# A change to a kernel

A Trainium2 kernel in raw Bass. Each change is traced through the code before it is run; then its result is given, and at the end why.

## The inputs

From the reference program:

~~~python
kernel_name = 'mk_conv_seq_d2_conv_nchw256_r2_4aa511'
~~~

The reference program's inputs, by name, type and shape:

~~~text
x: float32 [4, 128, 32, 32]
L0_conv_g_w: float32 [64, 128]
L0_conv_g_b: float32 [64]
L0_conv_theta_w: float32 [64, 128]
L0_conv_theta_b: float32 [64]
L0_conv_phi_w: float32 [64, 128]
L0_conv_phi_b: float32 [64]
L0_conv_out_w: float32 [128, 64]
L0_conv_out_b: float32 [128]
L1_conv_theta_w: float32 [128, 128]
L1_conv_theta_b: float32 [128]
L1_conv_phi_w: float32 [128, 128]
L1_conv_phi_b: float32 [128]
L1_conv_conv1_w: float32 [128, 128]
L1_conv_conv1_b: float32 [128]
~~~

## The kernel

This version passes the check below. Lines that stand in the diff are not repeated here, as marked.

~~~python
from contextlib import ExitStack
import concourse.bass as bass
from concourse import mybir
F32 = mybir.dt.float32
F32R = mybir.dt.float32r
ALU = mybir.AluOpType
ACT = mybir.ActivationFunctionType
AX = mybir.AxisListType
IMAGES = 4
C = 128
CI = 64
PIX = 1024
TILE = 128
TILES = PIX // TILE
BANK = 512
GROUPS = PIX // BANK
GT = TILES // GROUPS
PIECES = 4
CHUNKS_PER_PIECE = TILES // PIECES
W_PG, W_T, W_P, W_C = 0, C, 2 * C, 3 * C
B_T, B_P, B_C, B_O = 4 * C, 4 * C + 1, 4 * C + 2, 4 * C + 3
W_COLS = 4 * C + 4
I_T, I_O, I_TB = 0, C, 2 * C
I_COLS = 2 * C + 1
def build(nc, x, weights, inner, pg_bias, out):
    with ExitStack() as ctx:
        def sb(name, shape, dt=F32):
            return ctx.enter_context(nc.sbuf_tensor(name, shape, dt))
        def sem(name):
            return ctx.enter_context(nc.semaphore(name))
        w = sb("w", [C, W_COLS])
        wi = sb("wi", [CI, I_COLS])
# ... lines 33 to 58 stand in the diff
        numer = ctx.enter_context(nc.psum_tensor("numer", [C, BANK], F32))
        small = ctx.enter_context(nc.psum_tensor("small", [C, BANK], F32))
        S_SLOT = [0, 1, 1, 1, 0, 0, 0, 1]
# ... lines 62 to 84 stand in the diff
                image(b, True, True)
            image(IMAGES - 1, True, False)
        @block.sync
        def _(sp):
            sp.dma_start(X[:, :], x[0]).then_inc(x_loaded, 16)
            sp.dma_start(wi[:, :], inner).then_inc(w_loaded, 16)
            def load(b):
                sp.wait_ge(z_ready, b)
                sp.dma_start(X[:, :], x[b]).then_inc(x_loaded, 16)
# ... lines 94 to 100 stand in the diff
                store(b)
            store(IMAGES - 2)
            store(IMAGES - 1)
            for g in range(GROUPS):
                sp.wait_ge(stored[g], 16 * IMAGES)
        @block.tensor
        def _(pe):
            def phi_g(b):
                pe.wait_ge(x_loaded, (b + 1) * 16)
                for j in range(TILES):
                    mm = nc.tensor.matmul(ring[:, PG_SLOT, j * C:(j + 1) * C], X[:, j * TILE:(j + 1) * TILE],
                                          w[:, W_PG:W_PG + C], start=True, stop=True)
                mm.then_inc(pg_ready, 1)
            def inner_product(b):
                pe.wait_ge(pg_copied, b + 1)
                for j in range(TILES):
                    mm = nc.tensor.matmul(ring[0:CI, M_SLOT, 0:CI], pgT[:, j, CI:C], pgT[:, j, 0:CI],
                                          start=(j == 0), stop=(j == TILES - 1))
                mm.then_inc(m_ready, 1)
            def out_times_inner(b):
                pe.wait_ge(m_copied, b + 1)
                nc.tensor.matmul(small[:, 0:C], MT[:, :], wi[:, I_O:I_O + C],
                                 start=True, stop=True).then_inc(r_ready, 1)
            def fold(b):
                pe.wait_ge(r_copied, b + 1)
# ... lines 126 to 135 stand in the diff
                for j in range(TILES):
                    mm = nc.tensor.matmul(ring[:, V_SLOT, j * C:(j + 1) * C], Z[:, j * TILE:(j + 1) * TILE],
# ... lines 138 to 153 stand in the diff
                    mm = nc.tensor.transpose(turned[:, j * TILE:(j + 1) * TILE],
                                             P[:, t % 2, j * TILE:(j + 1) * TILE], identity[:, :])
                mm.then_inc(turned_ready, 1)
            def attend(b, g, i, first=False):
                if i == 0:
                    pe.wait_ge(turned_lo, b * TILES + (g + 1) * GT)
# ... lines 160 to 178 stand in the diff
            pe.wait_ge(pad_ready, 1)
# ... lines 180 to 273 stand in the diff
                                     scale=1.0 / PIX).then_inc(m_copied, 1)
# ... lines 275 to 302 stand in the diff
            def high_turned(b, t, has_prev):
                g, k = divmod(t, GT)
                if has_prev and k == 0:
                    act.wait_ge(pieces_done, (b - 1) * PIECES * GROUPS + (g + 1) * PIECES)
                act.wait_ge(turned_ready, b * TILES + t + 1)
# ... lines 308 to 383 stand in the diff
                nc.vector.tensor_tensor(PT_lo[:, g, :, k * TILE:(k + 1) * TILE],
# ... lines 385 to 399 stand in the diff
            nc.vector.tensor_scalar(phi_b[:, :], w[:, B_P:B_P + 1], float(C) ** -0.5, None,
# ... lines 401 to 438 stand in the diff
            nc.gpsimd.memset(identity[:, :], 0.0).then_inc(identity_ready, 1)
            pool.wait_ge(identity_ready, 1)
# ... lines 441 to 471 stand in the diff
    import numpy as np
    import concourse.bacc as bacc
    from concourse.bass_utils import run_bass_kernel_spmd
    n, c, h, wd = x.shape
    arrays = {
        "x_dram": np.ascontiguousarray(x.reshape(n, c, h * wd)),
        "weights_dram": np.concatenate(
            [L0_conv_phi_w.T, L0_conv_g_w.T, L1_conv_theta_w.T, L1_conv_phi_w.T, L1_conv_conv1_w.T,
             L1_conv_theta_b[:, None], L1_conv_phi_b[:, None], L1_conv_conv1_b[:, None],
             L0_conv_out_b[:, None]], axis=1),
        "inner_dram": np.concatenate([L0_conv_theta_w, L0_conv_out_w.T, L0_conv_theta_b[:, None]], axis=1),
        "pg_bias_dram": np.concatenate([L0_conv_phi_b, L0_conv_g_b])[None, :],
    }
    nc = bacc.Bacc("TRN2", target_bir_lowering=False, num_devices=1)
    args = [nc.dram_tensor(name, a.shape, mybir.dt.from_np(a.dtype), kind="ExternalInput").ap()
            for name, a in arrays.items()]
    args.append(nc.dram_tensor("out_dram", (n, c, h * wd), F32, kind="ExternalOutput").ap())
    build(nc, *args)
    r = run_bass_kernel_spmd(nc, [arrays], core_ids=[0])
    return r.results[0]["out_dram"].reshape(n, c, h, wd)
~~~

## The check

Each version is built for the chip and then run in the instruction-level simulator with its race detector on. The run must end, and the outputs must be finite and agree with the reference within bounds. A version can fail by a data race, a semaphore race, a deadlock, NaN or inf, wrong values, a read of memory that it has not written, or a refusal by the build. The simulator fills memory that was never written with NaN and refuses most reads of bytes that still belong to an earlier tile.

## Change 1, to the kernel above

~~~diff
--- before.py
+++ after.py
@@ -33,26 +33,30 @@
         pg_b = sb("pg_b", [C, C])
         phi_w = sb("phi_w", [C, C])
         phi_b = sb("phi_b", [C, 1])
+        T_w_hi, T_w_lo = sb("T_w_hi", [C, C], F32R), sb("T_w_lo", [C, C], F32R)
+        phi_w_hi, phi_w_lo = sb("phi_w_hi", [C, C], F32R), sb("phi_w_lo", [C, C], F32R)
         identity = sb("identity", [C, C])
+        table = sb("table", [C, 1])
         X = sb("X", [C, PIX])
+        X_hi, X_lo = sb("X_hi", [C, PIX], F32R), sb("X_lo", [C, PIX], F32R)
         pgT = sb("pgT", [C, TILES, C])
         MT = sb("MT", [CI, C])
         R = sb("R", [CI, C])
         AT = sb("AT", [C, C])
+        AT_hi, AT_lo = sb("AT_hi", [C, C], F32R), sb("AT_lo", [C, C], F32R)
         d = sb("d", [C, 1])
         Z = sb("Z", [C, PIX])
+        Z_hi, Z_lo = sb("Z_hi", [C, PIX], F32R), sb("Z_lo", [C, PIX], F32R)
         Zres = sb("Zres", [C, PIX])
         T_hi, T_lo = sb("T_hi", [C, PIX], F32R), sb("T_lo", [C, PIX], F32R)
         Phi_hi, Phi_lo = sb("Phi_hi", [C, PIX], F32R), sb("Phi_lo", [C, PIX], F32R)
-        V_hi, V_lo = sb("V_hi", [C, TILES, C], F32R), sb("V_lo", [C, TILES, C], F32R)
+        V_hi, V_lo = sb("V_hi", [C, TILES * C], F32R), sb("V_lo", [C, TILES * C], F32R)
         negmax = sb("negmax", [C, TILES])
         den = sb("den", [C, TILES])
         rden = sb("rden", [C, TILES])
         P = sb("P", [C, 2, PIX])
         PT_hi = sb("PT_hi", [C, GROUPS, TILES, BANK], F32R)
         PT_lo = sb("PT_lo", [C, GROUPS, TILES, BANK], F32R)
-        rdenB = sb("rdenB", [C, BANK])
-        scaled = sb("scaled", [C, GROUPS, BANK])
         result = sb("result", [C, GROUPS, BANK])
         ring = ctx.enter_context(nc.psum_tensor("ring", [C, 2, PIX], F32))
         turned = ctx.enter_context(nc.psum_tensor("turned", [C, PIX], F32))
@@ -62,23 +66,26 @@
         PG_SLOT, M_SLOT, V_SLOT, AX_SLOT, T_SLOT, PHI_SLOT = 0, 0, 1, 1, 0, 1
         w_loaded = sem("w_loaded")
         x_loaded = sem("x_loaded")
-        identity_ready, pad_ready = sem("identity_ready"), sem("pad_ready")
-        phi_w_ready = sem("phi_w_ready")
+        identity_ready, pad_ready, table_ready = sem("identity_ready"), sem("pad_ready"), sem("table_ready")
+        phi_w_ready, w_hi, w_lo = sem("phi_w_ready"), sem("w_hi"), sem("w_lo")
         pg_ready, pg_copied = sem("pg_ready"), sem("pg_copied")
         m_ready, m_copied = sem("m_ready"), sem("m_copied")
         r_ready, r_copied = sem("r_ready"), sem("r_copied")
         a_ready, a_copied = sem("a_ready"), sem("a_copied")
+        x_hi, x_lo, a_lo, z_hi, z_lo = (sem(n) for n in ("x_hi", "x_lo", "a_lo", "z_hi", "z_lo"))
         ax_ready, z_ready, zres_ready = sem("ax_ready"), sem("z_ready"), sem("zres_ready")
         t_ready, t_hi, t_lo = sem("t_ready"), sem("t_hi"), sem("t_lo")
         phi_ready, phi_hi, phi_lo = sem("phi_ready"), sem("phi_hi"), sem("phi_lo")
+        half = {n: sem("half_" + n) for n in ("ax", "z", "t", "t_hi", "t_lo", "phi", "phi_hi", "phi_lo")}
         v_ready, v_hi, v_lo = sem("v_ready"), sem("v_hi"), sem("v_lo")
         scores_ready, max_ready, probs_ready = sem("scores_ready"), sem("max_ready"), sem("probs_ready")
+        rden_ready, probs_normed = sem("rden_ready"), sem("probs_normed")
         turned_ready, turned_hi, turned_lo = sem("turned_ready"), sem("turned_hi"), sem("turned_lo")
-        pieces_done = sem("pieces_done")
-        rden_ready, rden_spread, rden_copied = sem("rden_ready"), sem("rden_spread"), sem("rden_copied")
-        scaled_ready, result_ready = sem("scaled_ready"), sem("result_ready")
+        pieces_done, result_ready = sem("pieces_done"), sem("result_ready")
         stored = [sem(f"stored{g}") for g in range(GROUPS)]
         block = ctx.enter_context(nc.Block())
+        def columns(h):
+            return slice(h * BANK, (h + 1) * BANK)
         def over_images(eng, image):
             image(0, False, True)
             with eng.Fori(1, IMAGES - 1) as b:
@@ -94,7 +101,7 @@
             def store(b):
                 for g in range(GROUPS):
                     sp.wait_ge(result_ready, b * GROUPS + g + 1)
-                    sp.dma_start(out[b, :, g * BANK:(g + 1) * BANK], result[:, g, :]).then_inc(stored[g], 16)
+                    sp.dma_start(out[b, :, columns(g)], result[:, g, :]).then_inc(stored[g], 16)
             load(1)
             with sp.Fori(0, IMAGES - 2) as b:
                 load(b + 2)
@@ -126,10 +133,15 @@
                 nc.tensor.matmul(small[:, 0:C], wi[:, I_T:I_T + C], R[:, :], start=True, stop=True)
                 nc.tensor.matmul(small[:, C:C + 1], R[:, :], wi[:, I_TB:I_TB + 1],
                                  start=True, stop=True).then_inc(a_ready, 1)
-            def conv(slot, weight, source, done):
-                for h in range(GROUPS):
-                    mm = nc.tensor.matmul(ring[:, slot, h * BANK:(h + 1) * BANK], weight,
-                                          source[:, h * BANK:(h + 1) * BANK], start=True, stop=True)
+            def conv_half(slot, weight, source, h, done):
+                nc.tensor.matmul(ring[:, slot, columns(h)], weight, source[:, columns(h)],
+                                 start=True, stop=True).then_inc(done, 1)
+            def three_passes(slot, lefts, rights, done):
+                (left_hi, left_lo), (right_hi, right_lo) = lefts, rights
+                for n, (left, right) in enumerate(((left_hi, right_hi), (left_hi, right_lo), (left_lo, right_hi))):
+                    for h in range(GROUPS):
+                        mm = nc.tensor.matmul(ring[:, slot, columns(h)], left, right[:, columns(h)],
+                                              start=(n == 0), stop=(n == 2))
                 mm.then_inc(done, 1)
             def values(b):
                 pe.wait_ge(probs_ready, b * TILES + 4)
@@ -138,16 +150,10 @@
                                           w[:, W_C:W_C + C], start=True, stop=True)
                 mm.then_inc(v_ready, 1)
             def scores(t):
-                slot = S_SLOT[t]
                 rows = slice(t * TILE, (t + 1) * TILE)
-                for n, (left, right) in enumerate(((T_hi, Phi_hi), (T_hi, Phi_lo), (T_lo, Phi_hi))):
-                    for h in range(GROUPS):
-                        cols = slice(h * BANK, (h + 1) * BANK)
-                        mm = nc.tensor.matmul(ring[:, slot, cols], left[:, rows], right[:, cols],
-                                              start=(n == 0), stop=(n == 2))
-                mm.then_inc(scores_ready, 1)
+                three_passes(S_SLOT[t], (T_hi[:, rows], T_lo[:, rows]), (Phi_hi, Phi_lo), scores_ready)
             def turn(b, t, first=False):
-                pe.wait_ge(probs_ready, b * TILES + t + 1)
+                pe.wait_ge(probs_normed, b * TILES + t + 1)
                 if not first:
                     pe.wait_ge(turned_lo, b * TILES + t)
                 for j in range(TILES):
@@ -160,19 +166,13 @@
                     if g == 0:
                         pe.wait_ge(v_lo, b + 1)
                     if not first:
-                        pe.wait_ge(scaled_ready, b * GROUPS + g)
+                        pe.wait_ge(result_ready, b * GROUPS + g)
                 for j in range(i * CHUNKS_PER_PIECE, (i + 1) * CHUNKS_PER_PIECE):
+                    chunk = slice(j * C, (j + 1) * C)
                     for n, (left, right) in enumerate(((V_hi, PT_hi), (V_hi, PT_lo), (V_lo, PT_hi))):
-                        mm = nc.tensor.matmul(numer[:, :], left[:, j, :], right[:, g, j, :],
+                        mm = nc.tensor.matmul(numer[:, :], left[:, chunk], right[:, g, j, :],
                                               start=(j == 0 and n == 0), stop=(j == TILES - 1 and n == 2))
                 mm.then_inc(pieces_done, 1)
-            def spread(b, g):
-                pe.wait_ge(rden_ready, b * GROUPS + g + 1)
-                for k in range(GT):
-                    t = g * GT + k
-                    mm = nc.tensor.transpose(small[:, k * TILE:(k + 1) * TILE],
-                                             rden[:, t:t + 1].broadcast_to([C, TILE]), identity[:, :])
-                mm.then_inc(rden_spread, 1)
             pe.wait_ge(w_loaded, 16 * 3)
             phi_g(0)
             inner_product(0)
@@ -180,94 +180,93 @@
             out_times_inner(0)
             fold(0)
             pe.wait_ge(a_copied, 1)
-            conv(AX_SLOT, AT[:, :], X, ax_ready)
-            pe.wait_ge(z_ready, 1)
-            conv(T_SLOT, w[:, W_T:W_T + C], Z, t_ready)
+            for h in range(GROUPS):
+                conv_half(AX_SLOT, AT[:, :], X, h, half["ax"])
             pe.wait_ge(phi_w_ready, 2)
-            conv(PHI_SLOT, phi_w[:, :], Z, phi_ready)
+            for h in range(GROUPS):
+                if h == 0:
+                    pe.wait_ge(half["z"], 1)
+                else:
+                    pe.wait_ge(z_ready, 1)
+                conv_half(T_SLOT, w[:, W_T:W_T + C], Z, h, half["t"])
+                conv_half(PHI_SLOT, phi_w[:, :], Z, h, half["phi"])
             pe.wait_ge(identity_ready, 2)
             def image(b, has_prev, has_next):
                 if has_prev:
+                    attend(b - 1, 0, 3)
                     turn(b - 1, 7)
-                    attend(b - 1, 0, 3)
-                    pe.wait_ge(a_copied, b + 1)
-                    spread(b - 1, 0)
                 pe.wait_ge(t_lo, b + 1)
                 pe.wait_ge(phi_lo, b + 1)
                 scores(0)
                 scores(1)
+                if has_prev:
+                    attend(b - 1, 1, 0)
                 turn(b, 0, first=not has_prev)
-                if has_prev:
-                    attend(b - 1, 1, 0)
                 if has_next:
                     phi_g(b + 1)
                 pe.wait_ge(probs_ready, b * TILES + 2)
                 scores(2)
+                if has_prev:
+                    attend(b - 1, 1, 1)
                 turn(b, 1)
-                if has_prev:
-                    attend(b - 1, 1, 1)
                 if has_next:
                     inner_product(b + 1)
                 pe.wait_ge(probs_ready, b * TILES + 3)
                 scores(3)
+                if has_prev:
+                    attend(b - 1, 1, 2)
                 turn(b, 2)
-                if has_prev:
-                    attend(b - 1, 1, 2)
-                    pe.wait_ge(rden_copied, (b - 1) * GROUPS + 1)
-                if has_next:
+                if has_next:
+                    pe.wait_ge(a_copied, b + 1)
                     out_times_inner(b + 1)
-                if has_next:
                     pe.wait_ge(m_copied, b + 2)
                 scores(4)
+                if has_prev:
+                    attend(b - 1, 1, 3)
                 turn(b, 3)
-                if has_prev:
-                    attend(b - 1, 1, 3)
-                    if has_next:
-                        pe.wait_ge(r_copied, b + 2)
-                    spread(b - 1, 1)
                 values(b)
                 if has_next:
-                    if has_prev:
-                        pe.wait_ge(rden_copied, (b - 1) * GROUPS + 2)
                     fold(b + 1)
                 pe.wait_ge(probs_ready, b * TILES + 5)
                 scores(5)
+                attend(b, 0, 0, first=not has_prev)
                 turn(b, 4)
-                attend(b, 0, 0, first=not has_prev)
-                if has_next:
-                    pe.wait_ge(a_copied, b + 2)
+                if has_next:
+                    pe.wait_ge(x_lo, b + 1)
+                    pe.wait_ge(a_lo, b + 1)
                     pe.wait_ge(v_lo, b + 1)
-                    conv(AX_SLOT, AT[:, :], X, ax_ready)
+                    three_passes(AX_SLOT, (AT_hi[:, :], AT_lo[:, :]), (X_hi, X_lo), ax_ready)
                 pe.wait_ge(probs_ready, b * TILES + 6)
                 scores(6)
+                attend(b, 0, 1)
                 turn(b, 5)
-                attend(b, 0, 1)
                 if has_next:
                     pe.wait_ge(z_ready, b + 2)
                 else:
                     pe.wait_ge(v_lo, b + 1)
                 scores(7)
+                if has_next:
+                    pe.wait_ge(w_lo, 2)
+                    pe.wait_ge(z_lo, b + 1)
+                    pe.wait_ge(probs_ready, b * TILES + 7)
+                    three_passes(T_SLOT, (T_w_hi[:, :], T_w_lo[:, :]), (Z_hi, Z_lo), t_ready)
+                attend(b, 0, 2)
                 turn(b, 6)
                 if has_next:
-                    conv(T_SLOT, w[:, W_T:W_T + C], Z, t_ready)
-                attend(b, 0, 2)
-                if has_next:
                     pe.wait_ge(probs_ready, b * TILES + 8)
-                    conv(PHI_SLOT, phi_w[:, :], Z, phi_ready)
+                    three_passes(PHI_SLOT, (phi_w_hi[:, :], phi_w_lo[:, :]), (Z_hi, Z_lo), phi_ready)
             over_images(pe, image)
             last = IMAGES - 1
+            attend(last, 0, 3)
             turn(last, 7)
-            attend(last, 0, 3)
-            pe.wait_ge(rden_copied, last * GROUPS)
-            spread(last, 0)
             for i in range(PIECES):
                 attend(last, 1, i)
-            pe.wait_ge(rden_copied, last * GROUPS + 1)
-            spread(last, 1)
         @block.scalar
         def _(act):
             act.dma_start(w[:, :], weights).then_inc(w_loaded, 16)
             act.dma_start(pg_b[:, :], pg_bias.broadcast_to([C, C])).then_inc(w_loaded, 16)
+            act.wait_ge(table_ready, 1)
+            nc.scalar.activation(table[:, :], table[:, :], ACT.Exp)
             def copy_m(b):
                 act.wait_ge(m_ready, b + 1)
                 nc.scalar.activation(MT[:, 0:CI], ring[0:CI, M_SLOT, 0:CI], ACT.Copy,
@@ -275,28 +274,35 @@
             def copy_r(b):
                 act.wait_ge(r_ready, b + 1)
                 nc.scalar.activation(R[:, :], small[0:CI, 0:C], ACT.Copy).then_inc(r_copied, 1)
-            def copy_a(b):
+            def copy_a(b, to):
                 act.wait_ge(a_ready, b + 1)
                 nc.scalar.activation(d[:, :], small[:, C:C + 1], ACT.Identity, bias=w[:, B_O:B_O + 1])
-                nc.scalar.activation(AT[:, :], small[:, 0:C], ACT.Copy).then_inc(a_copied, 1)
-            def high(t_or_phi, slot, ready, bias, done, b):
-                act.wait_ge(ready, b + 1)
-                nc.scalar.activation(t_or_phi[:, :], ring[:, slot, :], ACT.Identity, bias=bias).then_inc(done, 1)
+                nc.scalar.activation(to[:, :], small[:, 0:C], ACT.Copy).then_inc(a_copied, 1)
+            def high_x(b):
+                act.wait_ge(x_loaded, (b + 1) * 16)
+                act.wait_ge(ax_ready, b)
+                nc.scalar.activation(X_hi[:, :], X[:, :], ACT.Copy).then_inc(x_hi, 1)
+            def high_z(b):
+                act.wait_ge(z_ready, b + 1)
+                act.wait_ge(phi_ready, b)
+                nc.scalar.activation(Z_hi[:, :], Z[:, :], ACT.Copy).then_inc(z_hi, 1)
+            def high(hi, slot, bias, cols, done):
+                nc.scalar.activation(hi[:, cols], ring[:, slot, cols], ACT.Identity, bias=bias).then_inc(done, 1)
             def high_t(b):
-                high(T_hi, T_SLOT, t_ready, w[:, B_T:B_T + 1], t_hi, b)
+                act.wait_ge(t_ready, b + 1)
+                act.wait_ge(scores_ready, b * TILES)
+                high(T_hi, T_SLOT, w[:, B_T:B_T + 1], slice(0, PIX), t_hi)
             def high_phi(b):
-                high(Phi_hi, PHI_SLOT, phi_ready, phi_b[:, :], phi_hi, b)
+                act.wait_ge(phi_ready, b + 1)
+                high(Phi_hi, PHI_SLOT, phi_b[:, :], slice(0, PIX), phi_hi)
             def high_v(b, has_prev):
                 if has_prev:
                     act.wait_ge(pieces_done, b * PIECES * GROUPS)
                 act.wait_ge(v_ready, b + 1)
-                nc.scalar.activation(V_hi[:, :, :].rearrange("p j c -> p (j c)"), ring[:, V_SLOT, :],
-                                     ACT.Copy).then_inc(v_hi, 1)
+                nc.scalar.activation(V_hi[:, :], ring[:, V_SLOT, :], ACT.Copy).then_inc(v_hi, 1)
             def exps(b, t, has_prev):
                 if t >= 2 or has_prev:
                     act.wait_ge(turned_ready, b * TILES + t - 1)
-                if has_prev and t % GT == 0:
-                    act.wait_ge(rden_ready, (b - 1) * GROUPS + t // GT + 1)
                 act.wait_ge(max_ready, b * TILES + t + 1)
                 nc.scalar.activation(P[:, t % 2, :], ring[:, S_SLOT[t], :], ACT.Exp, bias=negmax[:, t:t + 1],
                                      accum_out=den[:, t:t + 1]).then_inc(probs_ready, 1)
@@ -308,76 +314,97 @@
                 nc.scalar.activation(PT_hi[:, g, :, k * TILE:(k + 1) * TILE],
                                      turned[:, :].rearrange("p (j r) -> p j r", j=TILES),
                                      ACT.Copy).then_inc(turned_hi, 1)
-            def copy_rden(b, g):
-                act.wait_ge(rden_spread, b * GROUPS + g + 1)
-                if g > 0 or not isinstance(b, int) or b > 0:
-                    act.wait_ge(scaled_ready, b * GROUPS + g)
-                nc.scalar.activation(rdenB[:, :], small[:, :], ACT.Copy).then_inc(rden_copied, 1)
             act.wait_ge(w_loaded, 16 * 3)
             copy_m(0)
             copy_r(0)
-            copy_a(0)
-            high_t(0)
+            copy_a(0, AT)
             act.wait_ge(phi_w_ready, 2)
-            high_phi(0)
+            for h in range(GROUPS):
+                act.wait_ge(half["t"], h + 1)
+                high(T_hi, T_SLOT, w[:, B_T:B_T + 1], columns(h), half["t_hi"])
+                act.wait_ge(half["phi"], h + 1)
+                high(Phi_hi, PHI_SLOT, phi_b[:, :], columns(h), half["phi_hi"])
             def image(b, has_prev, has_next):
-                for t in range(TILES):
-                    if t == 0:
+                if has_prev:
+                    high_turned(b - 1, 7, False)
+                exps(b, 0, has_prev)
+                for t in range(1, TILES):
+                    if t == TILES - 1 and has_next:
+                        exps(b, t, has_prev)
+                        high_t(b + 1)
+                        high_turned(b, t - 1, has_prev)
+                        high_phi(b + 1)
+                        break
+                    high_turned(b, t - 1, has_prev)
+                    exps(b, t, has_prev)
+                    if not has_next:
+                        if t == 4:
+                            high_v(b, has_prev)
+                        continue
+                    if t == 1:
+                        if not has_prev:
+                            nc.scalar.activation(T_w_hi[:, :], w[:, W_T:W_T + C], ACT.Copy).then_inc(w_hi, 1)
+                            nc.scalar.activation(phi_w_hi[:, :], phi_w[:, :], ACT.Copy).then_inc(w_hi, 1)
+                    if t == 2:
+                        copy_m(b + 1)
+                    if t == 3:
+                        copy_r(b + 1)
                         if has_prev:
-                            high_turned(b - 1, 7, False)
-                            copy_rden(b - 1, 0)
-                    else:
-                        high_turned(b, t - 1, has_prev)
-                    exps(b, t, has_prev)
-                    if t == 2 and has_next:
-                        copy_m(b + 1)
-                    if t == 3 and has_next:
-                        copy_r(b + 1)
+                            high_x(b + 1)
+                        else:
+                            act.wait_ge(x_loaded, 32)
+                            nc.scalar.activation(X_hi[:, :], X[:, :], ACT.Copy).then_inc(x_hi, 1)
                     if t == 4:
+                        high_v(b, has_prev)
+                        act.wait_ge(z_ready, b + 1)
+                        copy_a(b + 1, AT_hi)
+                    if t == 6:
                         if has_prev:
-                            copy_rden(b - 1, 1)
-                        high_v(b, has_prev)
-                        if has_next:
-                            act.wait_ge(z_ready, b + 1)
-                            copy_a(b + 1)
-                if has_next:
-                    act.wait_ge(scores_ready, (b + 1) * TILES)
-                    high_t(b + 1)
-                    high_phi(b + 1)
+                            high_z(b + 1)
+                        else:
+                            act.wait_ge(z_ready, 2)
+                            nc.scalar.activation(Z_hi[:, :], Z[:, :], ACT.Copy).then_inc(z_hi, 1)
             over_images(act, image)
-            last = IMAGES - 1
-            high_turned(last, 7, False)
-            copy_rden(last, 0)
-            copy_rden(last, 1)
+            high_turned(IMAGES - 1, 7, False)
         @block.vector
         def _(dve):
+            nc.vector.memset(table[:, :], 0.0).then_inc(table_ready, 1)
             def copy_pg(b):
                 dve.wait_ge(pg_ready, b + 1)
                 nc.vector.tensor_tensor(pgT[:, :, :], ring[:, PG_SLOT, :].rearrange("p (j c) -> p j c", j=TILES),
                                         pg_b[:, :].rearrange("p (a c) -> p a c", a=1).broadcast_to([C, TILES, C]),
                                         ALU.add).then_inc(pg_copied, 1)
-            def make_z(b):
-                dve.wait_ge(ax_ready, b + 1)
-                nc.vector.scalar_tensor_tensor(out=Z[:, :], in0=ring[:, AX_SLOT, :], scalar=d[:, :], in1=X[:, :],
-                                               op0=ALU.add, op1=ALU.add).then_inc(z_ready, 1)
-            def low(lo, hi, slot, hi_done, bias, done, b):
-                dve.wait_ge(hi_done, b + 1)
-                nc.vector.scalar_tensor_tensor(out=lo[:, :], in0=ring[:, slot, :], scalar=bias,
-                                               in1=hi[:, :].bitcast(F32), op0=ALU.add,
+            def make_z(cols, done):
+                nc.vector.scalar_tensor_tensor(out=Z[:, cols], in0=ring[:, AX_SLOT, cols], scalar=d[:, :],
+                                               in1=X[:, cols], op0=ALU.add, op1=ALU.add).then_inc(done, 1)
+            def low_a(b):
+                dve.wait_ge(a_copied, b + 1)
+                nc.vector.tensor_tensor(AT_lo[:, :], small[:, 0:C], AT_hi[:, :].bitcast(F32),
+                                        ALU.subtract).then_inc(a_lo, 1)
+            def low(lo, hi, slot, bias, cols, done):
+                nc.vector.scalar_tensor_tensor(out=lo[:, cols], in0=ring[:, slot, cols], scalar=bias,
+                                               in1=hi[:, cols].bitcast(F32), op0=ALU.add,
                                                op1=ALU.subtract).then_inc(done, 1)
             def low_t(b):
-                low(T_lo, T_hi, T_SLOT, t_hi, w[:, B_T:B_T + 1], t_lo, b)
+                dve.wait_ge(t_hi, b)
+                low(T_lo, T_hi, T_SLOT, w[:, B_T:B_T + 1], slice(0, PIX), t_lo)
             def low_phi(b):
-                low(Phi_lo, Phi_hi, PHI_SLOT, phi_hi, phi_b[:, :], phi_lo, b)
+                dve.wait_ge(phi_hi, b)
+                low(Phi_lo, Phi_hi, PHI_SLOT, phi_b[:, :], slice(0, PIX), phi_lo)
             def low_v(b):
                 dve.wait_ge(v_hi, b + 1)
-                nc.vector.tensor_tensor(V_lo[:, :, :].rearrange("p j c -> p (j c)"), ring[:, V_SLOT, :],
-                                        V_hi[:, :, :].rearrange("p j c -> p (j c)").bitcast(F32),
+                nc.vector.tensor_tensor(V_lo[:, :], ring[:, V_SLOT, :], V_hi[:, :].bitcast(F32),
                                         ALU.subtract).then_inc(v_lo, 1)
             def row_max(b, t):
                 dve.wait_ge(scores_ready, b * TILES + t + 1)
                 nc.vector.tensor_reduce(negmax[:, t:t + 1], ring[:, S_SLOT[t], :], AX.X, ALU.max,
                                         negate=True).then_inc(max_ready, 1)
+            def norm(b, t):
+                dve.wait_ge(probs_ready, b * TILES + t + 1)
+                nc.vector.reciprocal(rden[:, t:t + 1], den[:, t:t + 1]).then_inc(rden_ready, 1)
+                dve.wait_ge(rden_ready, b * TILES + t + 1)
+                nc.vector.tensor_scalar(P[:, t % 2, :], P[:, t % 2, :], rden[:, t:t + 1], None,
+                                        ALU.mult).then_inc(probs_normed, 1)
             def low_turned(b, t):
                 g, k = divmod(t, GT)
                 dve.wait_ge(turned_hi, b * TILES + t + 1)
@@ -385,15 +412,11 @@
                                         turned[:, :].rearrange("p (j r) -> p j r", j=TILES),
                                         PT_hi[:, g, :, k * TILE:(k + 1) * TILE].bitcast(F32),
                                         ALU.subtract).then_inc(turned_lo, 1)
-            def invert(b, g):
-                dve.wait_ge(probs_ready, b * TILES + (g + 1) * GT)
-                nc.vector.reciprocal(rden[:, g * GT:(g + 1) * GT],
-                                     den[:, g * GT:(g + 1) * GT]).then_inc(rden_ready, 1)
-            def scale(b, g):
-                dve.wait_ge(rden_copied, b * GROUPS + g + 1)
+            def finish(b, g):
                 dve.wait_ge(pieces_done, (b * GROUPS + g + 1) * PIECES)
                 dve.wait_ge(zres_ready, b * GROUPS + g + 1)
-                nc.vector.tensor_tensor(scaled[:, g, :], numer[:, :], rdenB[:, :], ALU.mult).then_inc(scaled_ready, 1)
+                nc.vector.tensor_tensor(result[:, g, :], numer[:, :], Zres[:, columns(g)],
+                                        ALU.add).then_inc(result_ready, 1)
             dve.wait_ge(w_loaded, 16 * 3)
             nc.vector.tensor_scalar(phi_w[:, :], w[:, W_P:W_P + C], float(C) ** -0.5, None,
                                     ALU.mult).then_inc(phi_w_ready, 1)
@@ -401,38 +424,54 @@
                                     ALU.mult).then_inc(phi_w_ready, 1)
             copy_pg(0)
             dve.wait_ge(a_copied, 1)
-            make_z(0)
-            low_t(0)
-            low_phi(0)
+            for h in range(GROUPS):
+                dve.wait_ge(half["ax"], h + 1)
+                make_z(columns(h), z_ready if h else half["z"])
+            for h in range(GROUPS):
+                dve.wait_ge(half["t_hi"], h + 1)
+                low(T_lo, T_hi, T_SLOT, w[:, B_T:B_T + 1], columns(h), t_lo if h else half["t_lo"])
+                dve.wait_ge(half["phi_hi"], h + 1)
+                low(Phi_lo, Phi_hi, PHI_SLOT, phi_b[:, :], columns(h), phi_lo if h else half["phi_lo"])
             def image(b, has_prev, has_next):
                 if has_prev:
                     low_turned(b - 1, 7)
-                    scale(b - 1, 0)
-                    invert(b - 1, 1)
+                    finish(b - 1, 0)
                 row_max(b, 0)
+                norm(b, 0)
                 for t in range(1, TILES):
                     row_max(b, t)
+                    if t == TILES - 1 and has_next:
+                        norm(b, t)
+                        low_t(b + 1)
+                        low_turned(b, t - 1)
+                        low_phi(b + 1)
+                        break
                     low_turned(b, t - 1)
+                    if t == 4 and has_prev:
+                        finish(b - 1, 1)
+                    norm(b, t)
                     if t == 1 and has_next:
                         copy_pg(b + 1)
+                        if not has_prev:
+                            dve.wait_ge(w_hi, 2)
+                            nc.vector.tensor_tensor(T_w_lo[:, :], w[:, W_T:W_T + C], T_w_hi[:, :].bitcast(F32),
+                                                    ALU.subtract).then_inc(w_lo, 1)
+                            nc.vector.tensor_tensor(phi_w_lo[:, :], phi_w[:, :], phi_w_hi[:, :].bitcast(F32),
+                                                    ALU.subtract).then_inc(w_lo, 1)
                     if t == 4:
-                        if has_prev:
-                            scale(b - 1, 1)
-                        invert(b, 0)
                         low_v(b)
+                        if has_next:
+                            low_a(b + 1)
                     if t == 5 and has_next:
                         dve.wait_ge(zres_ready, (b + 1) * GROUPS)
-                        dve.wait_ge(a_copied, b + 2)
-                        make_z(b + 1)
-                if has_next:
-                    low_t(b + 1)
-                    low_phi(b + 1)
+                        if has_prev:
+                            dve.wait_ge(z_lo, b)
+                        dve.wait_ge(ax_ready, b + 1)
+                        make_z(slice(0, PIX), z_ready)
             over_images(dve, image)
-            last = IMAGES - 1
-            low_turned(last, 7)
-            invert(last, 1)
-            scale(last, 0)
-            scale(last, 1)
+            low_turned(IMAGES - 1, 7)
+            for g in range(GROUPS):
+                finish(IMAGES - 1, g)
         @block.gpsimd
         def _(pool):
             nc.gpsimd.memset(MT[:, CI:C], 0.0).then_inc(pad_ready, 1)
@@ -441,31 +480,33 @@
             nc.gpsimd.affine_select(out=identity[:, :], in_=identity[:, :], compare_op=ALU.not_equal, fill=1.0,
                                     base=0, pattern=[[-1, C]], channel_multiplier=1).then_inc(identity_ready, 1)
             def residual(b, g):
-                cols = slice(g * BANK, (g + 1) * BANK)
-                nc.gpsimd.tensor_tensor(Zres[:, cols], Z[:, cols], w[:, B_C:B_C + 1].broadcast_to([C, BANK]),
-                                        ALU.add).then_inc(zres_ready, 1)
-            def finish(b, g, first=False):
-                pool.wait_ge(scaled_ready, b * GROUPS + g + 1)
-                pool.wait_ge(zres_ready, b * GROUPS + g + 1)
-                if not first:
-                    pool.wait_ge(stored[g], b * 16)
-                nc.gpsimd.tensor_tensor(result[:, g, :], scaled[:, g, :], Zres[:, g * BANK:(g + 1) * BANK],
-                                        ALU.add).then_inc(result_ready, 1)
+                nc.gpsimd.tensor_tensor(Zres[:, columns(g)], Z[:, columns(g)],
+                                        w[:, B_C:B_C + 1].broadcast_to([C, BANK]), ALU.add).then_inc(zres_ready, 1)
+            def low_x(b):
+                pool.wait_ge(x_hi, b)
+                nc.gpsimd.tensor_tensor(X_lo[:, :], X[:, :], X_hi[:, :].bitcast(F32),
+                                        ALU.subtract).then_inc(x_lo, 1)
+            def low_z(b):
+                pool.wait_ge(z_hi, b)
+                nc.gpsimd.tensor_tensor(Z_lo[:, :], Z[:, :], Z_hi[:, :].bitcast(F32),
+                                        ALU.subtract).then_inc(z_lo, 1)
             pool.wait_ge(w_loaded, 16 * 3)
             pool.wait_ge(z_ready, 1)
             for g in range(GROUPS):
                 residual(0, g)
-            def image(b, first=False):
-                pool.wait_ge(z_ready, b + 1)
+            low_x(1)
+            low_z(1)
+            def image(b, has_next):
                 for g in range(GROUPS):
-                    finish(b - 1, g, first)
-                    pool.wait_ge(result_ready, (b - 1) * GROUPS + g + 1)
+                    pool.wait_ge(stored[g], b * 16)
                     residual(b, g)
-            image(1, first=True)
-            with pool.Fori(2, IMAGES) as b:
-                image(b)
-            for g in range(GROUPS):
-                finish(IMAGES - 1, g)
+                    if g == 0 and has_next:
+                        low_x(b + 1)
+                if has_next:
+                    low_z(b + 1)
+            with pool.Fori(1, IMAGES - 1) as b:
+                image(b, True)
+            image(IMAGES - 1, False)
 def kernel(x, L0_conv_g_w, L0_conv_g_b, L0_conv_theta_w, L0_conv_theta_b, L0_conv_phi_w, L0_conv_phi_b,
            L0_conv_out_w, L0_conv_out_b, L1_conv_theta_w, L1_conv_theta_b, L1_conv_phi_w, L1_conv_phi_b,
            L1_conv_conv1_w, L1_conv_conv1_b):
~~~

### Trace

1. Hunks in diff order.
 - Buffers: adds F32R splits of T_w, phi_w, X, AT and Z, plus `table`; flattens V_hi/V_lo; drops rdenB and scaled.
 - Semaphores: adds table_ready, w_hi, w_lo, x_hi, x_lo, a_lo, z_hi, z_lo, a `half` dict of eight, and probs_normed; drops rden_spread, rden_copied and scaled_ready.
 - SP: `store` uses `columns(g)`.
 - PE: `conv` becomes `conv_half` (image 0) and `three_passes` (later images); `spread` goes; `turn` waits on probs_normed, `attend` on result_ready; the order inside `image` shifts.
 - ACT: warm-up Exp; `copy_a` takes a target; new high_x and high_z; `high` takes columns; image 0 uses the half semaphores; the order inside `image` changes.
 - DVE: table memset, low_a, in-place `norm`, `finish` in place of `scale`, split weights, halves for image 0.
 - Pool: `finish` leaves; low_x and low_z arrive.

2. Space. PT_hi and PT_lo take 2*8*512*4 = 32768 bytes per partition each. X, Z, T, Phi and V splits add 8192 per pair. All printed tensors come to about 145 KB per partition, against the roughly 208 KiB that the Trainium skill (SBUF) gives as usable. PSUM: ring takes 4 banks, turned 2, numer 1, small 1, eight in all. Closed.

3. Image 0 prologue on PE. `conv_half(AX_SLOT, AT[:, :], X, h, half["ax"])` runs twice: half_ax = 2 and ax_ready stays 0. Then for each h, `conv_half(T_SLOT, ..., half["t"])` and `conv_half(PHI_SLOT, ..., half["phi"])`: half_t = 2 and half_phi = 2. Thus t_ready and phi_ready also stay 0. Does PHI h=0, in slot 1 bank 0, overwrite AX data still being read? It waits `half["z"]` 1, incremented by make_z of that half; h=1 waits z_ready 1. Closed.

4. Image 0 prologue on ACT and DVE. `act.wait_ge(half["t"], h + 1)` is met at 1 and 2, likewise phi. The high writes increment half_t_hi and half_phi_hi, so t_hi and phi_hi stay 0. DVE's low writes end with `t_lo if h else half["t_lo"]`: t_lo = 1, phi_lo = 1. z_ready = 1. PE's `pe.wait_ge(t_lo, b + 1)` for b = 0 needs 1, which is met. The first image's start holds.

5. Image 0, t = 0 to 3. `norm` waits probs_ready t+1, writes rden, waits rden_ready t+1 before reading it as a scalar, and then scales P in place. That satisfies the Trainium skill's VectorE warning that a same-engine read-after-write needs a semaphore. `turn` waits probs_normed t+1, so it reads the scaled P. exps(2) into P[:,0] waits turned_ready 1, after transpose 0. Ring slot reuse: scores(2) waits probs_ready 2, scores(3) waits 3, scores(4) waits m_copied 2, and `values` waits probs_ready 4. No unordered access appears here.

6. Split weights: ACT writes T_w_hi and phi_w_hi after exps(1), w_hi = 2; DVE waits 2 and writes the lows, w_lo = 2; PE waits `w_lo` 2 before the T pass. phi_w itself was ordered by the earlier phi_w_ready 2. Closed.

7. X split for image 1: the `else` branch waits x_loaded 32 only, then x_hi = 1. Pool's `low_x(1)` waits x_hi 1, then x_lo = 1. load(1) waits z_ready 1, already met. AT_hi: copy_a(1, AT_hi) waits a_ready 2 and z_ready 1 (the readers of d), a_copied = 2; low_a(1) waits 2, a_lo = 1. PE waits x_lo 1, a_lo 1 and v_lo 1, runs AX and sets ax_ready = 1. DVE at t = 5 waits `ax_ready, b + 1` = 1 and zres_ready 2 (both residuals of image 0), then z_ready = 2. This place counts ax_ready from zero for image 0, consistent with step 3.

8. Z split for image 1: ACT at t = 6 waits z_ready 2, z_hi = 1; pool `low_z(1)` gives z_lo = 1. PE does scores(7) after z_ready 2, then waits w_lo 2, z_lo 1, probs_ready 7, and runs T: t_ready goes from 0 to 1. After probs_ready 8 it runs PHI: phi_ready goes from 0 to 1.

9. ACT at t = 7 of image 0: `exps(b, t, has_prev)` then `high_t(b + 1)`, that is high_t(1). Its text is `act.wait_ge(t_ready, b + 1)` with b = 1, so it needs t_ready >= 2. Is there another increment? `t_ready` is named on PE only in `three_passes(T_SLOT, ..., t_ready)`, and the prologue increments the distinct `half["t"]` ("half_t"). So the value is 1.

10. Can PE reach a second T pass? It lies in image 1, behind `pe.wait_ge(t_lo, b + 1)` with b = 1, needing t_lo 2. That comes from DVE's low_t(1), which waits `t_hi, b` = 1; t_hi is incremented only by high_t, and ACT stands before that instruction at t_ready >= 2. PE meets an earlier obstacle too: `attend(b - 1, 0, 3)` is followed by turn(0, 7), which waits turned_lo 7, and low_turned(0, 6) stands behind the blocked low_t on DVE. The circle is closed: ACT waits PE, PE waits DVE, DVE waits ACT.

11. Remaining counts. high_phi(1) needs phi_ready 2 with the value at 1, the same excess. high_x(2) in image 1 would need ax_ready 2, while the AX pass that raises it waits x_lo 2, which depends on high_x(2). high_z(2) needs phi_ready 2, before the PHI pass that gives it. These lie behind the first stop. By contrast, low_t and low_phi (`t_hi, b`) and low_x and low_z (`x_hi, b`) use the count that omits image 0.

12. Could a race come before the stop? The pool's residual(b) for b >= 1 reads Z behind low_z(b), which waited z_hi b, so Z is ordered. `finish` writes result only after zres_ready, and the residual for b >= 1 waited stored[g]. In image 0, small is rewritten by out_times_inner(1) only after a_copied 1, and by fold(1) after r_copied 2. T's write to slot 0 follows probs_ready 7 (t = 6) and PHI's write to slot 1 follows probs_ready 8 (t = 7). No earlier fault found.

13. Weighing: the wait in high_t(1) asks for 2 while only one increment can ever precede it, on every schedule. Nothing printed stops the kernel earlier by a race or an unwritten read; the Trainium skill does not say how the builder treats a gpsimd write to F32R, a minor uncertainty. The forecast is that the kernel hangs at the end of image 0.

Verdict before the run: it deadlocks (chance of passing: 3 in 100).

### Result

The version deadlocked.

~~~text
DeadlockException: Deadlock detected!
simulate(): machine quiescent with 25 timeline(s) still parked — deadlock:
  core 0 I-1209: parked on SemWait { wait: SyncWait { sync_type: semaphore, id: 125, ant_name: Some("t_hi"), wait_mode: sem_ge_imm, wait_value: Some(1), wait_reg: None }, receive_overhead_ns: 7 }
  core 0 I-1449: parked on SemWait { wait: SyncWait { sync_type: semaphore, id: 151, ant_name: Some("stored0"), wait_mode: sem_ge_reg, wait_value: None, wait_reg: Some("Pool_tmp_1446") }, receive_overhead_ns: 35 }
  core 0 I-1483: parked on SemWait { wait: SyncWait { sync_type: semaphore, id: 150, ant_name: Some("result_ready"), wait_mode: sem_ge_reg, wait_value: None, wait_reg: Some("SP_tmp_71") }, receive_overhead_ns: 0 }
  core 0 I-361: parked on SemWait { wait: SyncWait { sync_type: semaphore, id: 148, ant_name: Some("turned_lo"), wait_mode: sem_ge_reg, wait_value: None, wait_reg: Some("PE_tmp_358") }, receive_overhead_ns: 29 }
[cut]
~~~

## Trying a fix

Step 9 found it. The parked t_hi wait, value 1, is DVE's low_t(1) behind ACT's high_t(1), whose t_ready wait asks 2 where one increment exists; turned_lo, result_ready and stored0 follow. Step 11's phi_ready and ax_ready waits share the slip: all four omit no image 0.

~~~diff
--- before.py
+++ after.py
@@ -281,18 +281,18 @@
             def high_x(b):
                 act.wait_ge(x_loaded, (b + 1) * 16)
-                act.wait_ge(ax_ready, b)
+                act.wait_ge(ax_ready, b - 1)
                 nc.scalar.activation(X_hi[:, :], X[:, :], ACT.Copy).then_inc(x_hi, 1)
             def high_z(b):
                 act.wait_ge(z_ready, b + 1)
-                act.wait_ge(phi_ready, b)
+                act.wait_ge(phi_ready, b - 1)
                 nc.scalar.activation(Z_hi[:, :], Z[:, :], ACT.Copy).then_inc(z_hi, 1)
             def high(hi, slot, bias, cols, done):
                 nc.scalar.activation(hi[:, cols], ring[:, slot, cols], ACT.Identity, bias=bias).then_inc(done, 1)
             def high_t(b):
-                act.wait_ge(t_ready, b + 1)
+                act.wait_ge(t_ready, b)
                 act.wait_ge(scores_ready, b * TILES)
                 high(T_hi, T_SLOT, w[:, B_T:B_T + 1], slice(0, PIX), t_hi)
             def high_phi(b):
-                act.wait_ge(phi_ready, b + 1)
+                act.wait_ge(phi_ready, b)
                 high(Phi_hi, PHI_SLOT, phi_b[:, :], slice(0, PIX), phi_hi)
             def high_v(b, has_prev):
~~~

Image b's T and PHI passes raise t_ready and phi_ready to b, which high_t(b) and high_phi(b) now await. high_x(b) and high_z(b) await b - 1, the count of the previous readers of X_hi and Z_hi, so those overwrites stay ordered. No space is added. Recounting images 1 to 3 closes every printed wait. A later race or wrong value hidden by the deadlock, and Pool's F32R writes, remain the risk. Chance of passing: 87 in 100.

The patched version passed the check.

The pass bears out the four lowered counts together; no run tried one alone, and the patched version was not run on a chip. The patch cures the fault: high_t(b) and high_phi(b) still wait for their own passes, and high_x(b) and high_z(b) for the last readers of the old halves. It gives up no part of the change. The printed code shows no other place to mend.

## Why change 1 failed

The deciding rule is the code's count: a wait for at least a count must leave out any pass that signals elsewhere. In the kernel before the change, `conv(..., t_ready)` and `conv(..., phi_ready)` counted image 0, which made `b + 1` right. The Trainium skill (debugging hangs) lists an unsatisfiable semaphore wait as a cause of hangs, so a chip would hang as well.

The trace in hindsight. The forecast of a deadlock was right. Step 9 decided it, with step 3 showing that the half semaphores leave `t_ready` and `phi_ready` at 0 after the prologue, and step 4 the same for `t_hi` and `phi_hi`. Step 10's circle agrees with the printed waits.

Step 11's further excesses hold on recount. The failing run stopped before they were met, so none of them was seen to hang; the patched version lowers them too. Its pass also settles, for the builder and simulator only, step 13's doubt about Pool writing F32R tensors.

To carry over. When a prologue is moved to its own semaphores, recount every later wait on the old ones, those in a peeled first image included: each count, `b + 1` or `b`, that includes the prologue's increment must drop by one, unless the prologue's last part still raises the old semaphore, as `t_lo if h else half["t_lo"]` does.
